# A change to a kernel

A Trainium2 kernel in raw Bass. Each change is traced through the code before it is run; then its result is given, and at the end why.

## The inputs

From the reference program:

~~~python
kernel_name = 'mk_gnn_resnorm_d1_gnn_r8_99b27d'
_drawn_inputs = setup_inputs
def setup_inputs(seed: int=0):
    np.random.seed(seed)
    _w = jnp.asarray
    def _rec_inputs():
        import jax
        import jax.numpy as jnp
        _gk = jax.random.key(seed)
        x = -0.0003713 + 1 * jax.random.normal(jax.random.fold_in(_gk, 1), (6250, 128), jnp.float32)
        _s = jax.random.randint(jax.random.fold_in(_gk, 2), (100000,), 0, 6250, jnp.int32)
        _d = jax.random.randint(jax.random.fold_in(_gk, 3), (100000,), 0, 6250, jnp.int32)
        _loop = jnp.arange(6250, dtype=jnp.int32)
        src = jnp.concatenate([_s, _d, _loop])
        dst = jnp.concatenate([_d, _s, _loop])
        _o = jnp.argsort(dst, stable=True)
        src = src[_o]
        dst = dst[_o]
        edge_attr_128 = 5.93493e-05 + 1.00006 * jax.random.normal(jax.random.fold_in(_gk, 11), (206250, 128), jnp.float32)
        return (x, src, dst, edge_attr_128)
    x, src, dst, edge_attr_128 = _rec_inputs()
    def _L0_gnn_setup():
        import jax, jax.numpy as jnp
        import numpy as np
        N_NODES = 12500
        N_EDGES = 75000
        HIDDEN = 128
        key = jax.random.key(seed)
        ks = jax.random.split(key, 12)
        s = 0.05
        x = jax.random.normal(ks[0], (N_NODES, HIDDEN), dtype=jnp.float32)
        edge_index = jax.random.randint(ks[1], (2, N_EDGES), 0, N_NODES, dtype=jnp.int64)
        edge_features = jax.random.normal(ks[2], (N_EDGES, HIDDEN), dtype=jnp.float32)
        global_feat = jax.random.normal(ks[3], (1, HIDDEN), dtype=jnp.float32)
        W_c = jax.random.normal(ks[4], (3 * HIDDEN, HIDDEN), dtype=jnp.float32) * s
        b_c = jnp.zeros((HIDDEN,), dtype=jnp.float32)
        W1 = jax.random.normal(ks[5], (HIDDEN, HIDDEN), dtype=jnp.float32) * s
        b1 = jnp.zeros((HIDDEN,), dtype=jnp.float32)
        W2 = jax.random.normal(ks[6], (HIDDEN, HIDDEN), dtype=jnp.float32) * s
        b2 = jnp.zeros((HIDDEN,), dtype=jnp.float32)
        W3 = jax.random.normal(ks[7], (HIDDEN, HIDDEN), dtype=jnp.float32) * s
        b3 = jnp.zeros((HIDDEN,), dtype=jnp.float32)
        return {'x': x, 'edge_index': edge_index, 'edge_features': edge_features, 'global_feat': global_feat, 'W_c': W_c, 'b_c': b_c, 'W1': W1, 'b1': b1, 'W2': W2, 'b2': b2, 'W3': W3, 'b3': b3}
    _L0_gnn_all = _L0_gnn_setup()
    _L0_gnn_in = {k: v for k, v in _L0_gnn_all.items() if k in ('global_feat', 'W_c', 'b_c', 'W1', 'b1', 'W2', 'b2', 'W3', 'b3')}
    del _L0_gnn_all
    return {'x': x, 'src': src, 'dst': dst, 'edge_attr_128': edge_attr_128, 'L0_gnn_global_feat': _L0_gnn_in['global_feat'], 'L0_gnn_W_c': _L0_gnn_in['W_c'], 'L0_gnn_b_c': _L0_gnn_in['b_c'], 'L0_gnn_W1': _L0_gnn_in['W1'], 'L0_gnn_b1': _L0_gnn_in['b1'], 'L0_gnn_W2': _L0_gnn_in['W2'], 'L0_gnn_b2': _L0_gnn_in['b2'], 'L0_gnn_W3': _L0_gnn_in['W3'], 'L0_gnn_b3': _L0_gnn_in['b3']}
def setup_inputs(seed=0):
    import zlib
    import numpy as np
    out = dict(_drawn_inputs(seed))
    spreads = {'L0_gnn_b_c': (0.0, 0.8),
     'L0_gnn_b1': (0.0, 0.8),
     'L0_gnn_b2': (0.0, 0.303),
     'L0_gnn_b3': (0.0, 0.1)}
    factors = {}
    for name, (base, spread) in spreads.items():
        noise = np.random.default_rng([zlib.crc32(name.encode()), seed]).standard_normal(out[name].shape)
        drawn = base * np.exp(spread * noise) if base else spread * noise
        out[name] = jnp.asarray(drawn.astype(out[name].dtype))
    for name, factor in factors.items():
        out[name] = (out[name] * factor).astype(out[name].dtype)
    return out
~~~

## The kernel

This version passes the check below. Parts that the changes do not touch are left out, as marked.

~~~python
import concourse.bass as bass
from concourse import mybir
from contextlib import ExitStack
def gnn_edge_sum_mlp_layernorm(nc, x, xT, src, feats, glob, W_c, b_c, W1, b1, W2, b2, W3, b3, out):
    fp32, bf16, i32 = mybir.dt.float32, mybir.dt.bfloat16, mybir.dt.int32
    ALU = mybir.AluOpType
    ACT = mybir.ActivationFunctionType
    P = 128
    N, D = x.shape
    E = src.shape[0]
    COLS = E // P
    REST = E - COLS * P
    TILES = COLS + 1
    QUAD = 4
# ... lines 15 to 30 stand in the diff
    src_v = src[0:COLS * P].rearrange("(p t) -> p t", t=COLS)
    tables = [nc.dram_tensor(f"node_table{k}", (ROWS, D), fp32, kind="Internal").ap() for k in range(TABLES)]
    tables_v = [t.rearrange("(p t) f -> p (t f)", t=NT) for t in tables]
    x_v = x.rearrange("(p t) f -> p (t f)", t=NT)
    out_v = out.rearrange("(p t) f -> p (t f)", t=NT)
    ctx = ExitStack()
    with ctx:
        def sb(name, shape, dt=fp32):
            return ctx.enter_context(nc.sbuf_tensor(name, shape, dt))
        def sem(name):
            return ctx.enter_context(nc.semaphore(name))
# ... lines 42 to 48 stand in the diff
        parts = sb("parts", [P, 2, 3, GROUP * D], bf16)
        rest = sb("rest", [P, 2, GROUP * D])
        same = sb("same", [P, 2, QUAD * P], bf16)
# ... lines 52 to 58 stand in the diff
        spare_f = sb("spare_f", [P, 1])
        power_i = sb("power_i", [P, 1], i32)
        power = power_i[:, :].bitcast(fp32)
        power16 = sb("power16", [P, 1], bf16)
        limit = sb("limit", [P, 1])
        wc = sb("wc", [P, 3, D])
        w1 = sb("w1", [P, D])
        w2 = sb("w2", [P, D])
        w3 = sb("w3", [P, D])
        wcT = sb("wcT", [P, 2, D])
        wxa = sb("wxa", [P, 2, D])
        col_glob = sb("col_glob", [P, 1])
        col_bc = sb("col_bc", [P, 1])
        col_b1 = sb("col_b1", [P, 1])
        col_b2 = sb("col_b2", [P, 1])
        const_c = sb("const_c", [P, 1])
        const_1 = sb("const_1", [P, 1])
        b3row = sb("b3row", [1, D])
        b3all = sb("b3all", [P, D])
# ... lines 78 to 91 stand in the diff
        logv = sb("logv", [P, 2, CH])
        guess = sb("guess", [P, 2, CH])
        newt = sb("newt", [P, 2, 3, CH])
        TSLOTS = 4
        assert 2 * TABLES * CH * D == SLOTS * GROUP * D and 4 * CH * D == 2 * GROUP * D
        tab = [buf[:, 2 * h:2 * h + 2, :].rearrange("p a (k n) -> p (a k) n", k=2)
               for buf in (rows, feat) for h in range(2)]
        HSLOTS = 4
        parts_f = parts[:, :, :, :].rearrange("p s j n -> p (s j n)").bitcast(fp32)
# ... lines 101 to 107 stand in the diff
        pads_set = sem("pads_set")
        consts_a = sem("consts_a")
        consts_set = sem("consts_set")
        spare_set = sem("spare_set")
# ... lines 112 to 125 stand in the diff
        rows_ready = sem("rows_ready")
        moved_ready = sem("moved_ready")
        index_ready = sem("index_ready")
        weights_loaded = sem("weights_loaded")
        x_loaded = sem("x_loaded")
        turned_w = sem("turned_w")
        turned_w_copied = sem("turned_w_copied")
        const_c_done = sem("const_c_done")
        const_c_ready = sem("const_c_ready")
        folded = sem("folded")
        folded_ready = sem("folded_ready")
        const_1_done = sem("const_1_done")
        const_1_ready = sem("const_1_ready")
        b3_spread = sem("b3_spread")
        b3_ready = sem("b3_ready")
# ... lines 141 to 144 left out
        aggT_ready = sem("aggT_ready")
# ... lines 146 to 153 left out
        newt_b = sem("newt_b")
        newt_c = sem("newt_c")
        rstd_ready = sem("rstd_ready")
        normed = sem("normed")
        out_sent = sem("out_sent")
        feats_loaded = [sem(f"feats_loaded{s}") for s in range(SLOTS)]
        part_zeroed = [sem(f"part_zeroed{n}") for n in range(2)]
        table_settled = [sem(f"table_settled{k}") for k in range(TABLES)]
        tab_loaded = [sem(f"tab_loaded{s}") for s in range(TSLOTS)]
        lin_done = [sem(f"lin{n}_done") for n in (1, 2)]
        abs_done = [sem(f"abs{n}_done") for n in (1, 2)]
        exp_done = [sem(f"exp{n}_done") for n in (1, 2)]
        log_done = [sem(f"log{n}_done") for n in (1, 2)]
        hidden = [sem(f"hidden{n}_ready") for n in (1, 2)]
# ... lines 168 to 182 stand in the diff
            return isinstance(i, int) and (i, s) == (BODIES, len(TAIL) - 1)
        def scatters(k, i, t):
            if isinstance(i, int) and i == 0:
                return ORDER[:t].count(k)
            return i * (SLOTS * GROUP // TABLES) + (t + TABLES - 1 - k) // TABLES
        def scattered_before(eng, i, s):
            if isinstance(i, int) and i == 0:
                return
            for k in range(TABLES):
                if isinstance(i, int) and i == 1:
                    wait(eng, table_settled[k], ORDER[:(s + 1) * GROUP].count(k) * 16)
                else:
                    eng.wait_ge(table_settled[k], groups(i, s + 1 - SLOTS, GROUP // TABLES * 16))
        ZC = 10
        WRITES = NT // ZC
        def zeroed(eng, n):
            eng.wait_ge(part_zeroed[n % 2], (n // 2 + 1) * 16)
        block = ctx.enter_context(nc.Block())
        @block.sync
        def _(sp):
            sp.dma_start(ids_i[:, 0:COLS], src_v).then_inc(ids_loaded, 16)
            sp.wait_ge(pads_set, 1)
# ... lines 205 to 242 stand in the diff
            def store(c):
                t0, nt = chunks[c]
                sp.wait_ge(normed, t0 + nt)
                for a, b in ((0, 112), (112, NP_)):
                    sp.dma_start(out_v[a:b, t0 * D:(t0 + nt) * D], xn[a:b, t0 * D:(t0 + nt) * D])\
                      .then_inc(out_sent, 16)
            for c, (t0, nt) in enumerate(chunks):
                wait(sp, half_ready, 2 * (c + 1 - TSLOTS))
# ... lines 251 to 256 stand in the diff
                store(c)
            sp.wait_ge(out_sent, 32 * NCH)
        @block.gpsimd
        def _(pool):
            pool.iota(ids_i[:, COLS:PADDED], [[0, PADDED - COLS]], base=N, channel_multiplier=1)\
                .then_inc(pads_set, 1)
            pool.iota(spare_i[:, :], [[0, 1]], base=N, channel_multiplier=1).then_inc(consts_a, 1)
# ... lines 264 to 273 stand in the diff
                    for t in range(q * QUAD, (q + 1) * QUAD):
                        n = s * GROUP + t
                        first = isinstance(i, int) and i == 0
                        k = ORDER[n] if first else n % TABLES
                        if first and ORDER.index(k) == n:
                            zeroed(pool, (k + 1) * WRITES - 2)
                            zeroed(pool, (k + 1) * WRITES - 1)
                        wait(pool, table_settled[k], scatters(k, i, n) * 16)
                        if not isinstance(i, int):
                            pool.nop(nofuse=True)
                        pool.indirect_dma_start(
                            tables[k], bass.IndirectOffsetOnAxis(ap=index[:, s, t:t + 1], axis=0),
                            rows[:, s, t * D:(t + 1) * D], None, compute_op=ALU.add)\
                            .then_inc(table_settled[k], 16)
# ... lines 288 to 294 stand in the diff
                                       tab[c % TSLOTS][:, 2 * h + 1, 0:nt * D], ALU.add).then_inc(half_ready, 1)
            def normalise(c):
                t0, nt = chunks[c]
                pool.wait_ge(shift_ready, c + 1)
                for t in range(nt):
                    part = xn[:, (t0 + t) * D:(t0 + t + 1) * D]
                    pool.tensor_scalar(part, part, newt[0:NP_, c % 2, 2, t:t + 1], newt[0:NP_, c % 2, 1, t:t + 1],
                                       ALU.mult, ALU.add).then_inc(normed, 1)
            for step in range(-2, NCH + 5):
                if 0 <= step + 2 < NCH:
                    add_tables(step + 2)
                if step >= 5:
# ... lines 307 to 313 stand in the diff
            dve.tensor_copy(spare_f[:, :], spare_i[:, :]).then_inc(spare_set, 1)
            dve.tensor_scalar(limit[:, :], power, 2.5, None, ALU.mult).then_inc(spare_set, 1)
            dve.wait_ge(consts_set, 1)
            dve.tensor_copy(ident16[:, :], ident[:, :]).then_inc(ident_cast, 1)
            dve.tensor_copy(power16[:, :], power).then_inc(ident_cast, 1)
# ... lines 319 to 334 stand in the diff
                dve.tensor_tensor(rest[:, s % 2, 0:n], feat[:, s % SLOTS, 0:n], parts[:, s % 2, 0, 0:n],
                                  ALU.subtract).then_inc(rest_ready, 1)
            def split_low(i, s, n):
                dve.wait_ge(mid_ready, groups(i, s + 1))
                dve.tensor_tensor(parts[:, s % 2, 2, 0:n], rest[:, s % 2, 0:n], parts[:, s % 2, 1, 0:n],
                                  ALU.subtract).then_inc(low_ready, 1)
            def compare(i, s, q):
                dve.wait_ge(ids_spread, groups(i, s, QG) + (q + 1))
# ... lines 343 to 353 stand in the diff
                scattered_before(dve, i, s)
# ... lines 355 to 380 stand in the diff
               .then_inc(xb_ready, 1)
            def copy_sums(c):
# ... lines 383 to 389 stand in the diff
                dve.scalar_tensor_tensor(act_h[:, layer, c % 2, 0:n], act_z[:, layer, c % 2, 0:n], 0.0,
                                         act_a[:, layer, c % 2, 0:n], ALU.max, ALU.add).then_inc(hidden[layer], 1)
            def residual(c):
                t0, nt = chunks[c]
                part = xn[:, t0 * D:(t0 + nt) * D]
                dve.wait_ge(lin3_done, c + 1)
                if c == 0:
                    dve.wait_ge(xb_ready, 1)
                dve.tensor_tensor(part, part, ps[0:NP_, LIN3 + c % 2, 0:nt * D], ALU.add).then_inc(resid_done, 1)
            def statistics(c):
                t0, nt = chunks[c]
                dve.wait_ge(resid_done, c + 1)
                for t in range(nt):
                    dve.bn_stats(stats[0:NP_, c % 2, t, :], xn[:, (t0 + t) * D:(t0 + t + 1) * D])\
                       .then_inc(stats_done, 1)
                for t in range(nt):
                    dve.wait_ge(stats_done, t0 + t + 1)
                    dve.bn_aggr(mv[0:NP_, c % 2, t, :], stats[0:NP_, c % 2, t, :]).then_inc(aggr_done, 1)
                dve.wait_ge(aggr_done, t0 + nt)
                dve.tensor_scalar(var[0:NP_, c % 2, 0:nt], mv[0:NP_, c % 2, 0:nt, 1], EPS, None, ALU.add)\
                   .then_inc(var_ready, 1)
            def rstd(c):
                t0, nt = chunks[c]
                s = c % 2
                r0, v = guess[0:NP_, s, 0:nt], var[0:NP_, s, 0:nt]
                sq, br, r = (newt[0:NP_, s, j, 0:nt] for j in range(3))
                dve.wait_ge(guess_ready, c + 1)
                if c >= 2:
                    dve.wait_ge(normed, sum(n for _, n in chunks[:c - 1]))
# ... lines 419 to 422 left out
                dve.tensor_scalar(sq, br, -0.5, 1.5, ALU.mult, ALU.add).then_inc(newt_c, 1)
# ... lines 424 to 426 left out
                dve.scalar_tensor_tensor(br, mv[0:NP_, s, 0:nt, 0], -1.0, r, ALU.mult, ALU.mult)\
                   .then_inc(shift_ready, 1)
            for step in range(NCH + 4):
                for lag, part in ((0, copy_sums), (3, residual), (1, lambda c: softplus(0, c)), (3, statistics),
                                  (2, lambda c: softplus(1, c)), (4, rstd)):
                    if 0 <= step - lag < NCH:
                        part(step - lag)
        @block.scalar
        def _(act):
            act.preload_act_table_set("natural_log_exp_and_others")
            act.dma_start(wc[:, :, :], W_c.rearrange("(c k) m -> k c m", c=3)).then_inc(weights_loaded, 16)
            for w_sb, w in ((w1, W1), (w2, W2), (w3, W3)):
                act.dma_start(w_sb[:, :], w).then_inc(weights_loaded, 16)
            for c_sb, v in ((col_glob, glob.rearrange("a k -> (a k)")), (col_bc, b_c), (col_b1, b1), (col_b2, b2)):
# ... lines 441 to 447 stand in the diff
                act.wait_ge(rest_ready, groups(i, s + 1))
                act.activation(parts[:, s % 2, 1, 0:n], rest[:, s % 2, 0:n], ACT.Copy).then_inc(mid_ready, 1)
            def copy_rows(i, s, q):
# ... lines 451 to 457 stand in the diff
                    split_top(i, s + 1, n)
                scattered_before(act, i, s)
                copy_rows(i, s, 0)
                if not is_last(i, s):
# ... lines 462 to 467 stand in the diff
            act.wait_ge(turned_w, 1)
            act.activation(wcT[:, :, :], ps[:, 5, 0:2 * D], ACT.Copy).then_inc(turned_w_copied, 1)
            act.wait_ge(const_c_done, 1)
            act.activation(const_c[:, :], ps[:, 6, 0:1], ACT.Identity, bias=col_bc[:, :]).then_inc(const_c_ready, 1)
            act.wait_ge(b3_spread, 1)
            act.activation(b3all[:, :], ps[:, 7, 0:D], ACT.Copy).then_inc(b3_ready, 1)
            act.wait_ge(folded, 1)
            act.activation(wxa[:, :, :], ps[:, 5, 2 * D:4 * D], ACT.Copy).then_inc(folded_ready, 1)
            act.wait_ge(const_1_done, 1)
            act.activation(const_1[:, :], ps[:, 6, 1:2], ACT.Identity, bias=col_b1[:, :]).then_inc(const_1_ready, 1)
            act.wait_ge(const_1_ready, 1)
            def log1p_exp(layer, c):
                n = chunks[c][1] * NP_
                a = act_a[:, layer, c % 2, 0:n]
                act.wait_ge(lin_done[layer], c + 1)
                wait(act, hidden[layer], c - 1)
                z = ps[:, (LIN1, LIN2)[layer] + c % 2, 0:n]
                bias = (const_1, col_b2)[layer]
                act.activation(act_z[:, layer, c % 2, 0:n], z, ACT.Identity, bias=bias[:, :])
# ... lines 487 to 491 left out
            def guess_rstd(c):
                nt = chunks[c][1]
                act.wait_ge(var_ready, c + 1)
                act.activation(logv[0:NP_, c % 2, 0:nt], var[0:NP_, c % 2, 0:nt], ACT.Ln).then_inc(logv_done, 1)
                act.wait_ge(logv_done, c + 1)
                wait(act, shift_ready, c - 1)
                act.activation(guess[0:NP_, c % 2, 0:nt], logv[0:NP_, c % 2, 0:nt], ACT.Exp, scale=-0.5)\
                   .then_inc(guess_ready, 1)
            for step in range(NCH + 4):
                if 0 <= step - 1 < NCH:
                    log1p_exp(0, step - 1)
                if 0 <= step - 2 < NCH:
                    log1p_exp(1, step - 2)
                if 0 <= step - 4 < NCH:
                    guess_rstd(step - 4)
        @block.tensor
        def _(pe):
            def spread(i, s, q):
                if q == 0:
                    pe.wait_ge(codes_staged, groups(i, s + 1))
                for t in range(QUAD):
                    mm = pe.matmul(ps[:, SPREAD + q, t * P:(t + 1) * P],
# ... lines 514 to 520 stand in the diff
                    wait(pe, rows_ready, groups(i, s - 1, QG) + (q + 1))
                    for t in range(QUAD):
                        j = q * QUAD + t
                        matrix = same[:, q, t * P:(t + 1) * P]
                        for part in range(3):
                            pe.matmul(ps[:, SUMS + q, t * D:(t + 1) * D], matrix,
                                      parts[:, s % 2, part, j * D:(j + 1) * D], start=(part == 0), stop=(part == 2))
                        mm = pe.matmul(ps[:, COUNTS, s * GROUP + j:s * GROUP + j + 1], matrix, power16[:, :],
                                       start=True, stop=True)
# ... lines 530 to 535 stand in the diff
            over_groups(pe, sum_group)
            pe.wait_ge(weights_loaded, 16 * 9)
            pe.wait_ge(ones_set, 2)
            for part in range(2):
                mm = pe.matmul(ps[:, 5, part * D:(part + 1) * D], wc[:, part, :], ident[:, :], start=True, stop=True)
            mm.then_inc(turned_w, 1)
            pe.matmul(ps[:, 6, 0:1], wc[:, 2, :], col_glob[:, :], start=True, stop=True).then_inc(const_c_done, 1)
            pe.matmul(ps[:, 7, 0:D], ones[:, :], b3row[:, :], start=True, stop=True).then_inc(b3_spread, 1)
            pe.wait_ge(turned_w_copied, 1)
            for part in range(2):
                mm = pe.matmul(ps[:, 5, (2 + part) * D:(3 + part) * D], wcT[:, part, :], w1[:, :],
                               start=True, stop=True)
            mm.then_inc(folded, 1)
            pe.wait_ge(const_c_ready, 1)
            pe.matmul(ps[:, 6, 1:2], w1[:, :], const_c[:, :], start=True, stop=True).then_inc(const_1_done, 1)
            def turn(c):
                pe.wait_ge(half_ready, 2 * (c + 1))
                wait(pe, aggT_ready, c - 1)
                for t in range(chunks[c][1]):
                    for h in range(2):
                        mm = pe.matmul(ps[:, TURN + c % 2, t * NP_:(t + 1) * NP_],
                                       half[c % HSLOTS][0:NP_, h, t * D:(t + 1) * D], ident[0:NP_, 0:NP_],
                                       start=(h == 0), stop=(h == 1))
                mm.then_inc(turned, 1)
            def linear1(c):
                t0, nt = chunks[c]
                out1 = ps[:, LIN1 + c % 2, 0:nt * NP_]
# ... lines 563 to 569 stand in the diff
                pe.matmul(out1, wxa[:, 1, :], aggT[:, c % 2, 0:nt * NP_], start=False, stop=True)\
                  .then_inc(lin_done[0], 1)
            def linear2(c):
                n = chunks[c][1] * NP_
                pe.wait_ge(hidden[0], c + 1)
                wait(pe, abs_done[1], c - 1)
                pe.matmul(ps[:, LIN2 + c % 2, 0:n], w2[:, :], act_h[:, 0, c % 2, 0:n], start=True, stop=True)\
                  .then_inc(lin_done[1], 1)
            def linear3(c):
                pe.wait_ge(hidden[1], c + 1)
                wait(pe, resid_done, c - 1)
                for t in range(chunks[c][1]):
                    mm = pe.matmul(ps[0:NP_, LIN3 + c % 2, t * D:(t + 1) * D],
                                   act_h[:, 1, c % 2, t * NP_:(t + 1) * NP_], w3[:, :], start=True, stop=True)
                mm.then_inc(lin3_done, 1)
            for step in range(NCH + 3):
                for lag, part in enumerate((turn, linear1, linear2, linear3)):
                    if 0 <= step - lag < NCH:
                        part(step - lag)
def kernel(**inputs):
# ... lines 590 to 594 left out
    given = {
        "x": inputs["x"],
        "xT": np.asarray(inputs["x"]).reshape(125, 50, 128).transpose(2, 1, 0).reshape(128, 6250),
        "src": inputs["src"], "feats": inputs["edge_attr_128"],
# ... lines 599 to 611 left out
~~~

## The check

Each version is built for the chip and then run in the instruction-level simulator with its race detector on. The run must end, and the outputs must be finite and agree with the reference within bounds. A version can fail by a data race, a semaphore race, a deadlock, NaN or inf, wrong values, a read of memory that it has not written, or a refusal by the build. The simulator fills memory that was never written with NaN and refuses most reads of bytes that still belong to an earlier tile.

## Change 1, to the kernel above

~~~diff
--- before.py
+++ after.py
@@ -15,16 +15,29 @@
     GROUP = 8
     QG = GROUP // QUAD
     SLOTS = 4
-    BODIES = TILES // (SLOTS * GROUP)
-    LEFT = TILES - BODIES * SLOTS * GROUP
+    BATCHES = 4
+    SPANS = 11
+    SPAN = -(-N // SPANS)
+    HALVES = (SPAN - SPAN // 2, SPAN // 2)
+    PIECE = 3
+    BATCH = SPANS * PIECE
+    DENSE = BATCHES * BATCH
+    BLOCKS = (6, 6, 6, 5, 5, 5)
+    assert sum(BLOCKS) == BATCH and DENSE < COLS
+    BODIES = (TILES - DENSE) // (SLOTS * GROUP)
+    LEFT = TILES - DENSE - BODIES * SLOTS * GROUP
     TAIL = [min(GROUP, LEFT - t) // QUAD for t in range(0, LEFT, GROUP)]
-    PADDED = (BODIES * SLOTS + len(TAIL)) * GROUP
+    AHEAD = 2
+    assert BODIES == AHEAD + BATCHES * SPANS
+    PADDED = DENSE + (BODIES * SLOTS + 2) * GROUP
+    EARLY = {(0, 0): [0], (0, 1): [1], (0, 2): [2], (0, 3): [3],
+             (1, 0): [4, 5], (1, 1): [6, 7], (1, 2): [8, 9], (1, 3): [10]}
     TABLES = 4
     ORDER = [0, 0, 0, 0, 1, 0, 1, 0, 1, 2, 0, 1, 2, 0, 1, 2, 3, 1, 2, 3, 1, 2, 3, 2, 3, 1, 3, 2, 3, 2, 3, 3]
     NP_ = 125
     NT = N // NP_
     ROWS = P * NT
-    assert NP_ * NT == N and ROWS >= N + P and LEFT % QUAD == 0 and QG == 2 and len(TAIL) == 2
+    assert NP_ * NT == N and ROWS >= N + P and LEFT % QUAD == 0 and QG == 2 and len(TAIL) >= 1
     assert len(ORDER) == SLOTS * GROUP and all(ORDER.count(k) == len(ORDER) // TABLES for k in range(TABLES))
     EPS = 1e-5
     feats_v = feats[0:COLS * P, :].rearrange("(p t) f -> p (t f)", t=COLS)
@@ -42,7 +55,6 @@
         ids_i = sb("ids_i", [P, PADDED], i32)
         code_i = sb("code_i", [P, PADDED], mybir.dt.uint16)
         code16 = code_i[:, :].bitcast(mybir.dt.float16)
-        code_f = sb("code_f", [P, PADDED])
         to_spare = sb("to_spare", [P, PADDED])
         code_now = sb("code_now", [P, SLOTS, GROUP], mybir.dt.float16)
         feat = sb("feat", [P, SLOTS, GROUP * D])
@@ -52,7 +64,16 @@
         rows = sb("rows", [P, SLOTS, GROUP * D])
         moved = sb("moved", [P, SLOTS, GROUP])
         index = sb("index", [P, SLOTS, GROUP], i32)
-        zeros = sb("zeros", [P, 10 * D])
+        splits = sb("splits", [P, 2, 3, BATCH * D], bf16)
+        dfeat = sb("dfeat", [P, PIECE * D])
+        drest = sb("drest", [P, PIECE * D])
+        away = sb("away", [P, 2, BATCH])
+        SPAN2 = SPAN + SPAN % 2
+        steps = sb("steps", [P, SPAN2], mybir.dt.float16)
+        hot = sb("hot", [P, 2, max(BLOCKS), SPAN2], bf16)
+        sums = sb("sums", [P, SPANS * SPAN])
+        zeros = sums[:, 0:10 * D]
+        zero_tile = sb("zero_tile", [P, D])
         ident = sb("ident", [P, P])
         ident16 = sb("ident16", [P, P], mybir.dt.float16)
         spare_i = sb("spare_i", [P, 1], i32)
@@ -78,14 +99,15 @@
         ones = sb("ones", [1, P])
         eps = sb("eps", [P, 1])
         xn = sb("xn", [NP_, NT * D])
-        xt = sb("xt", [P, NT * NP_])
         CH = 4
         chunks = [(c, min(CH, NT - c)) for c in range(0, NT, CH)]
         NCH = len(chunks)
         aggT = sb("aggT", [P, 2, CH * NP_])
-        act_a = sb("act_a", [P, 2, 2, CH * NP_])
-        act_z = sb("act_z", [P, 2, 2, CH * NP_])
-        act_h = sb("act_h", [P, 2, 2, CH * NP_])
+        late = splits[:, :, :, :].rearrange("p b j n -> p (b j n)").bitcast(fp32)
+        xt = late[:, 0:N]
+        act_a, act_z, act_h = (
+            late[:, N + n * 4 * CH * NP_:N + (n + 1) * 4 * CH * NP_].rearrange("p (l s n) -> p l s n", l=2, s=2)
+            for n in range(3))
         stats = sb("stats", [P, 2, CH, 6])
         mv = sb("mv", [P, 2, CH, 2])
         var = sb("var", [P, 2, CH])
@@ -101,7 +123,7 @@
         half = [rest[:, h, :].rearrange("p (h n) -> p h n", h=2) for h in range(2)] \
             + [parts_f[:, h * 2 * CH * D:(h + 1) * 2 * CH * D].rearrange("p (h n) -> p h n", h=2) for h in range(2)]
         ps = ctx.enter_context(nc.psum_tensor("ps", [P, 8, 512], fp32))
-        SPREAD, SUMS, COUNTS = 0, 2, 4
+        SPREAD, SUMS, COUNTS, SPANBANK = 0, 2, 4, 5
         TURN, LIN1, LIN2, LIN3 = 0, 2, 4, 6
         zeros_set = sem("zeros_set")
         ones_set = sem("ones_set")
@@ -112,14 +134,23 @@
         ident_cast = sem("ident_cast")
         ids_loaded = sem("ids_loaded")
         codes_made = sem("codes_made")
-        codes_read = sem("codes_read")
         codes_staged = sem("codes_staged")
         spare_made = sem("spare_made")
         top_ready = sem("top_ready")
         rest_ready = sem("rest_ready")
         mid_ready = sem("mid_ready")
         low_ready = sem("low_ready")
-        rest_zeroed = sem("rest_zeroed")
+        short_loaded = sem("short_loaded")
+        dfeat_loaded = sem("dfeat_loaded")
+        dtop_ready = sem("dtop_ready")
+        drest_ready = sem("drest_ready")
+        dmid_ready = sem("dmid_ready")
+        dlow_ready = sem("dlow_ready")
+        steps_set = sem("steps_set")
+        away_ready = sem("away_ready")
+        hot_made = sem("hot_made")
+        hot_free = sem("hot_free")
+        flushed = sem("flushed")
         ids_spread = sem("ids_spread")
         same_ready = sem("same_ready")
         summed = sem("summed")
@@ -168,15 +199,25 @@
         def wait(eng, s, value):
             if not isinstance(value, int) or value > 0:
                 eng.wait_ge(s, value)
-        def over_groups(eng, do):
-            for i in range(2):
+        def over_groups(eng, do, before_batch=lambda b: None):
+            for i in range(AHEAD):
                 for s in range(SLOTS):
-                    do(i, s, QG)
-            with eng.Fori(2, BODIES) as i:
-                for s in range(SLOTS):
-                    do(i, s, QG)
+                    do(i, s, QG, None)
+            for b in range(BATCHES):
+                before_batch(b)
+                with eng.Fori(0, SPANS) as c:
+                    for s in range(SLOTS):
+                        do(c + (AHEAD + b * SPANS), s, QG, (b, c))
             for s, quads in enumerate(TAIL):
-                do(BODIES, s, quads)
+                do(BODIES, s, quads, None)
+        def pieces(i, s, dense):
+            if dense is None:
+                return [(n, 0, n) for n in EARLY.get((i, s), [])]
+            b, c = dense
+            return [(c + (b + 1) * SPANS, b + 1, c)] if s == 1 and b + 1 < BATCHES else []
+        def block_of(s, q):
+            n = s * QG + q
+            return n if n < len(BLOCKS) else None
         def groups(i, s, per=1):
             return i * (SLOTS * per) + s * per
         def is_last(i, s):
@@ -205,38 +246,51 @@
             sp.dma_start(ids_i[0:REST, COLS:TILES], src[COLS * P:E].rearrange("(p t) -> p t", t=1))\
               .then_inc(ids_loaded, 16)
             def load(i, s):
-                sp.dma_start(feat[:, s, :], feats_v[:, bass.ds(groups(i, s, GROUP * D), GROUP * D)])\
+                sp.dma_start(feat[:, s, :], feats_v[:, bass.ds(groups(i, s, GROUP * D) + DENSE * D, GROUP * D)])\
                   .then_inc(feats_loaded[s], 16)
+            def load_piece(n):
+                wait(sp, drest_ready, n)
+                sp.dma_start(dfeat[:, :], feats_v[:, bass.ds(n * (PIECE * D), PIECE * D)])\
+                  .then_inc(dfeat_loaded, 16)
             def load_x(t):
                 sp.dma_start(xn[:, bass.ds(t * D, D)], x_v[:, bass.ds(t * D, D)]).then_inc(x_loaded, 16)
-                sp.dma_start(xt[:, bass.ds(t * NP_, NP_)], xT[:, bass.ds(t * NP_, NP_)]).then_inc(x_loaded, 16)
             load(0, 0)
             load(0, 1)
-            sp.wait_ge(zeros_set, 1)
+            sp.wait_ge(zeros_set, 2)
             for n in range(TABLES * WRITES):
                 k, j = divmod(n, WRITES)
                 if n >= 2:
                     zeroed(sp, n - 2)
-                sp.dma_start(tables_v[k][:, j * ZC * D:(j + 1) * ZC * D], zeros[:, :])\
+                sp.dma_start(tables_v[k][:, j * ZC * D:(j + 1) * ZC * D], zeros)\
                   .then_inc(part_zeroed[n % 2], 16)
                 if n in (0, 2):
                     load(0, 2 + n // 2)
-            load_x(0)
-            assert BODIES == NT
-            with sp.Fori(1, BODIES) as i:
-                load_x(i)
+            load_piece(0)
+            def load_body(i, spare_time):
                 for s in range(SLOTS):
                     sp.wait_ge(rest_ready, groups(i, s + 1 - SLOTS))
                     load(i, s)
+                    spare_time(s)
+            load_body(1, lambda s: [load_piece(n) for n in EARLY.get((0, s + 1), [])])
+            load_body(2, lambda s: [load_piece(n) for n in EARLY.get((1, s), [])])
+            for t in range(NT - (BODIES - 3)):
+                load_x(t)
+            with sp.Fori(0, (BATCHES - 1) * SPANS) as m:
+                load_body(m + 3, lambda s: load_piece(m + SPANS) if s == 0 else None)
+                load_x(m + (NT - (BODIES - 3)))
+            with sp.Fori(3 + (BATCHES - 1) * SPANS, BODIES) as i:
+                load_body(i, lambda s: None)
+                load_x(i + (NT - BODIES))
             for s, quads in enumerate(TAIL):
                 sp.wait_ge(rest_ready, groups(BODIES, s + 1 - SLOTS))
                 if not is_last(BODIES, s):
                     load(BODIES, s)
             n = (TAIL[-1] * QUAD - 1) * D
-            at = groups(BODIES, s, GROUP * D)
+            at = groups(BODIES, s, GROUP * D) + DENSE * D
+            sp.dma_start(feat[0:REST, s, n:n + D], feats[COLS * P:E, :]).then_inc(short_loaded, 16)
+            sp.dma_start(feat[REST:P, s, n:n + D], zero_tile[REST:P, :]).then_inc(short_loaded, 16)
+            sp.wait_ge(short_loaded, 32)
             sp.dma_start(feat[:, s, 0:n], feats_v[:, at:at + n]).then_inc(feats_loaded[s], 16)
-            sp.wait_ge(rest_zeroed, 1)
-            sp.dma_start(feat[0:REST, s, n:n + D], feats[COLS * P:E, :]).then_inc(feats_loaded[s], 16)
             for k in range(TABLES):
                 sp.wait_ge(table_settled[k], TILES // TABLES * 16)
             STORE_LAG = 9
@@ -251,6 +305,8 @@
                 for k in range(TABLES):
                     sp.dma_start(tab[c % TSLOTS][:, k, 0:nt * D], tables_v[k][:, t0 * D:(t0 + nt) * D])\
                       .then_inc(tab_loaded[c % TSLOTS], 16)
+                sp.dma_start(xt[:, t0 * NP_:(t0 + nt) * NP_], xT[:, t0 * NP_:(t0 + nt) * NP_])\
+                  .then_inc(tab_loaded[c % TSLOTS], 16)
                 if c >= STORE_LAG:
                     store(c - STORE_LAG)
             for c in range(NCH - STORE_LAG, NCH):
@@ -264,10 +320,12 @@
             pool.iota(power_i[:, :], [[0, 1]], base=(127 + 60) << 23, channel_multiplier=-(1 << 23))\
                 .then_inc(consts_a, 1)
             pool.memset(ident[:, :], 0.0).then_inc(consts_a, 1)
+            pool.iota(steps[:, :], [[1, SPAN2]], base=0, channel_multiplier=0,
+                      allow_small_or_imprecise_dtypes=True).then_inc(steps_set, 1)
             pool.wait_ge(consts_a, 3)
             pool.affine_select(out=ident[:, :], in_=ident[:, :], compare_op=ALU.not_equal, fill=1.0, base=0,
                                pattern=[[-1, P]], channel_multiplier=1).then_inc(consts_set, 1)
-            def scatter(i, s, quads):
+            def scatter(i, s, quads, dense):
                 pool.wait_ge(index_ready, groups(i, s + 1))
                 for q in range(quads):
                     pool.wait_ge(rows_ready, groups(i, s, QG) + (q + 1))
@@ -288,7 +346,7 @@
             over_groups(pool, scatter)
             def add_tables(c):
                 nt = chunks[c][1]
-                pool.wait_ge(tab_loaded[c % TSLOTS], 16 * TABLES * (c // TSLOTS + 1))
+                pool.wait_ge(tab_loaded[c % TSLOTS], 16 * (TABLES + 1) * (c // TSLOTS + 1))
                 wait(pool, turned, c + 1 - HSLOTS)
                 for h in range(2):
                     pool.tensor_tensor(half[c % HSLOTS][:, h, 0:nt * D], tab[c % TSLOTS][:, 2 * h, 0:nt * D],
@@ -307,7 +365,8 @@
                     normalise(step - 5)
         @block.vector
         def _(dve):
-            dve.memset(zeros[:, :], 0.0).then_inc(zeros_set, 1)
+            dve.memset(zeros, 0.0).then_inc(zeros_set, 1)
+            dve.memset(zero_tile[:, :], 0.0).then_inc(zeros_set, 1)
             dve.memset(ones[:, :], 1.0).then_inc(ones_set, 1)
             dve.memset(eps[:, :], EPS).then_inc(ones_set, 1)
             dve.wait_ge(consts_a, 3)
@@ -319,16 +378,14 @@
             dve.wait_ge(ids_loaded, 32)
             dve.tensor_scalar(code_i[:, :], ids_i[:, :], 1024.0, None, ALU.add).then_inc(codes_made, 1)
             def stage(i, s):
-                dve.tensor_copy(code_now[:, s % SLOTS, :], code16[:, bass.ds(groups(i, s, GROUP), GROUP)])\
+                dve.tensor_copy(code_now[:, s % SLOTS, :], code16[:, bass.ds(groups(i, s, GROUP) + DENSE, GROUP)])\
                    .then_inc(codes_staged, 1)
             dve.wait_ge(codes_made, 1)
             stage(0, 0)
             stage(0, 1)
-            dve.tensor_copy(code_f[:, :], code16).then_inc(codes_read, 1)
             dve.wait_ge(spare_set, 2)
             dve.tensor_scalar(to_spare[:, :], ids_i[:, :], -1.0, spare_f[:, :], ALU.mult, ALU.add)\
                .then_inc(spare_made, 1)
-            dve.wait_ge(codes_read, 1)
             dve.wait_ge(spare_made, 1)
             def split_rest(i, s, n):
                 dve.wait_ge(top_ready, groups(i, s + 1))
@@ -343,11 +400,11 @@
                 dve.tensor_tensor(
                     same[:, q, :].rearrange("p (t e) -> p t e", t=QUAD),
                     ps[:, SPREAD + q, :].rearrange("p (t e) -> p t e", t=QUAD),
-                    code_f[:, bass.ds(groups(i, s, GROUP) + q * QUAD, QUAD)].unsqueeze(2).to_broadcast([P, QUAD, P]),
+                    code16[:, bass.ds(groups(i, s, GROUP) + (DENSE + q * QUAD), QUAD)].unsqueeze(2).to_broadcast([P, QUAD, P]),
                     ALU.is_equal).then_inc(same_ready, 1)
             def number(i, s, quads):
                 n = quads * QUAD
-                at = bass.ds(groups(i, s, GROUP), n)
+                at = bass.ds(groups(i, s, GROUP) + DENSE, n)
                 dve.wait_ge(summed, groups(i, s, QG) + quads)
                 dve.scalar_tensor_tensor(moved[:, s, 0:n], ps[:, COUNTS, s * GROUP:s * GROUP + n], limit[:, :],
                                          to_spare[:, at], ALU.is_ge, ALU.mult).then_inc(moved_ready, 1)
@@ -355,26 +412,56 @@
                 dve.wait_ge(moved_ready, groups(i, s + 1))
                 dve.tensor_tensor(index[:, s, 0:n], moved[:, s, 0:n], ids_i[:, at], ALU.add)\
                    .then_inc(index_ready, 1)
-            def mark(i, s, quads):
+            def split_pieces(todo):
+                for n, b, at in todo:
+                    into = bass.ds(at * (PIECE * D), PIECE * D)
+                    wait(dve, dlow_ready, n)
+                    dve.wait_ge(dtop_ready, n + 1)
+                    dve.tensor_tensor(drest[:, :], dfeat[:, :], splits[:, b % 2, 0, into], ALU.subtract)\
+                       .then_inc(drest_ready, 1)
+                    dve.wait_ge(dmid_ready, n + 1)
+                    dve.tensor_tensor(splits[:, b % 2, 2, into], drest[:, :], splits[:, b % 2, 1, into],
+                                      ALU.subtract).then_inc(dlow_ready, 1)
+            def mark_nodes(b, c, k):
+                dve.wait_ge(away_ready, c + (b * (SPANS + 1) + 1))
+                dve.wait_ge(hot_free, (c + b * SPANS) * len(BLOCKS) + (k + 1))
+                for u in range(BLOCKS[k]):
+                    n = sum(BLOCKS[:k]) + u
+                    last = dve.tensor_scalar(hot[:, k % 2, u, :], steps[:, :], away[:, b % 2, n:n + 1], None,
+                                             ALU.is_equal)
+                last.then_inc(hot_made, 1)
+            def flush(b, c):
+                dve.wait_ge(hot_free, (c + b * SPANS) * len(BLOCKS) + (len(BLOCKS) + 2))
+                for h, n in enumerate(HALVES):
+                    into = sums[:, bass.ds(c * SPAN + h * HALVES[0], n)]
+                    if b == 0:
+                        dve.tensor_copy(into, ps[:, SPANBANK + h, 0:n]).then_inc(flushed, 1)
+                    else:
+                        dve.tensor_tensor(into, into, ps[:, SPANBANK + h, 0:n], ALU.add).then_inc(flushed, 1)
+                dve.tensor_scalar(away[:, b % 2, :], away[:, b % 2, :], float(-SPAN), None, ALU.add)\
+                   .then_inc(away_ready, 1)
+            def mark(i, s, quads, dense):
                 tail = isinstance(i, int) and i == BODIES
                 n = (TAIL[s + 1] * QUAD if tail and s + 1 < len(TAIL) else GROUP) * D
-                if tail and s == 0:
-                    end = TAIL[-1] * QUAD * D
-                    dve.memset(feat[:, len(TAIL) - 1, end - D:end], 0.0).then_inc(rest_zeroed, 1)
-                compare(i, s, 0)
-                if not tail:
-                    stage(i, s + 2)
-                if not is_last(i, s):
-                    split_rest(i, s + 1, n)
-                if quads > 1:
-                    compare(i, s, 1)
-                if not is_last(i, s):
-                    split_low(i, s + 1, n)
+                for q in range(quads):
+                    compare(i, s, q)
+                    if dense is not None and block_of(s, q) is not None:
+                        mark_nodes(*dense, block_of(s, q))
+                    if q == 0 and not tail:
+                        stage(i, s + 2)
+                    if not is_last(i, s):
+                        (split_rest if q == 0 else split_low)(i, s + 1, n)
                 number(i, s, quads)
+                split_pieces(pieces(i, s, dense))
+                if dense is not None and s == SLOTS - 1:
+                    flush(*dense)
+            def first_span(b):
+                dve.tensor_copy(away[:, b % 2, :], ids_i[:, b * BATCH:(b + 1) * BATCH]).then_inc(away_ready, 1)
             split_rest(0, 0, GROUP * D)
             split_low(0, 0, GROUP * D)
-            over_groups(dve, mark)
-            dve.wait_ge(x_loaded, 32 * NT)
+            dve.wait_ge(steps_set, 1)
+            over_groups(dve, mark, first_span)
+            dve.wait_ge(x_loaded, 16 * NT)
             dve.wait_ge(b3_ready, 1)
             x3 = xn[:, :].rearrange("p (t f) -> p t f", f=D)
             dve.tensor_tensor(x3, x3, b3all[0:NP_, :].unsqueeze(1).to_broadcast([NP_, NT, D]), ALU.add)\
@@ -383,7 +470,11 @@
                 n = chunks[c][1] * NP_
                 dve.wait_ge(turned, c + 1)
                 wait(dve, lin_done[0], c - 1)
-                dve.tensor_copy(aggT[:, c % 2, 0:n], ps[:, TURN + c % 2, 0:n]).then_inc(aggT_ready, 1)
+                t0, nt = chunks[c]
+                dve.tensor_tensor(aggT[:, c % 2, 0:n].rearrange("f (t p) -> f t p", p=NP_),
+                                  ps[:, TURN + c % 2, 0:n].rearrange("f (t p) -> f t p", p=NP_),
+                                  sums[:, 0:N].rearrange("f (p t) -> f t p", t=NT)[:, t0:t0 + nt, :],
+                                  ALU.add).then_inc(aggT_ready, 1)
             def softplus(layer, c):
                 n = chunks[c][1] * NP_
                 dve.wait_ge(log_done[layer], c + 1)
@@ -441,7 +532,7 @@
                 act.dma_start(c_sb[:, :], v.rearrange("(k a) -> k a", a=1)).then_inc(weights_loaded, 16)
             act.dma_start(b3row[:, :], b3.rearrange("(a k) -> a k", a=1)).then_inc(weights_loaded, 16)
             def split_top(i, s, n):
-                act.wait_ge(feats_loaded[s % SLOTS], (i + s // SLOTS) * 16 + (32 if is_last(i, s) else 16))
+                act.wait_ge(feats_loaded[s % SLOTS], (i + s // SLOTS) * 16 + 16)
                 wait(act, summed, groups(i, s - 1, QG))
                 act.activation(parts[:, s % 2, 0, 0:n], feat[:, s % SLOTS, 0:n], ACT.Copy).then_inc(top_ready, 1)
             def split_mid(i, s, n):
@@ -451,7 +542,16 @@
                 act.wait_ge(summed, groups(i, s, QG) + (q + 1))
                 act.activation(rows[:, s, q * QUAD * D:(q + 1) * QUAD * D], ps[:, SUMS + q, :],
                                ACT.Copy).then_inc(rows_ready, 1)
-            def move(i, s, quads):
+            def split_pieces(todo):
+                for n, b, at in todo:
+                    into = bass.ds(at * (PIECE * D), PIECE * D)
+                    act.wait_ge(dfeat_loaded, n * 16 + 16)
+                    if b >= 2:
+                        act.wait_ge(hot_free, (b - 1) * SPANS * len(BLOCKS) + 2)
+                    act.activation(splits[:, b % 2, 0, into], dfeat[:, :], ACT.Copy).then_inc(dtop_ready, 1)
+                    act.wait_ge(drest_ready, n + 1)
+                    act.activation(splits[:, b % 2, 1, into], drest[:, :], ACT.Copy).then_inc(dmid_ready, 1)
+            def move(i, s, quads, dense):
                 tail = isinstance(i, int) and i == BODIES
                 n = (TAIL[s + 1] * QUAD if tail and s + 1 < len(TAIL) else GROUP) * D
                 if not is_last(i, s):
@@ -462,6 +562,7 @@
                     split_mid(i, s + 1, n)
                 if quads > 1:
                     copy_rows(i, s, 1)
+                split_pieces(pieces(i, s, dense))
             split_top(0, 0, GROUP * D)
             split_mid(0, 0, GROUP * D)
             over_groups(act, move)
@@ -514,7 +615,19 @@
                                    code_now[:, s % SLOTS, q * QUAD + t:q * QUAD + t + 1].to_broadcast([P, P]),
                                    ident16[:, :], start=True, stop=True)
                 mm.then_inc(ids_spread, 1)
-            def sum_group(i, s, quads):
+            def sum_nodes(b, c, k):
+                if k == 0:
+                    pe.wait_ge(dlow_ready, (b + 1) * SPANS)
+                pe.wait_ge(hot_made, (c + b * SPANS) * len(BLOCKS) + (k + 1))
+                for u in range(BLOCKS[k]):
+                    n = sum(BLOCKS[:k]) + u
+                    for part in range(3):
+                        for h, w in enumerate(HALVES):
+                            mm = pe.matmul(ps[:, SPANBANK + h, 0:w], splits[:, b % 2, part, n * D:(n + 1) * D],
+                                           hot[:, k % 2, u, h * HALVES[0]:h * HALVES[0] + w],
+                                           start=(n == 0 and part == 0), stop=(n == BATCH - 1 and part == 2))
+                mm.then_inc(hot_free, 1)
+            def sum_group(i, s, quads, dense):
                 pe.wait_ge(low_ready, groups(i, s + 1))
                 for q in range(quads):
                     pe.wait_ge(same_ready, groups(i, s, QG) + (q + 1))
@@ -530,6 +643,9 @@
                     mm.then_inc(summed, 1)
                     if not is_last(i, s) and not (isinstance(i, int) and i == BODIES and q >= TAIL[s + 1]):
                         spread(i, s + 1, q)
+                    if dense is not None and block_of(s, q) is not None:
+                        sum_nodes(*dense, block_of(s, q))
+            pe.sem_inc(hot_free, 2)
             pe.wait_ge(ident_cast, 2)
             for q in range(QG):
                 spread(0, 0, q)
@@ -563,7 +679,6 @@
                 if c == 0:
                     pe.wait_ge(folded_ready, 1)
                     pe.wait_ge(const_1_ready, 1)
-                    pe.wait_ge(x_loaded, 32 * NT)
                 wait(pe, abs_done[0], c - 1)
                 pe.matmul(out1, wxa[:, 0, :], xt[:, t0 * NP_:(t0 + nt) * NP_], start=True, stop=False)
                 pe.wait_ge(aggT_ready, c + 1)
~~~

### Trace

1. The diff in order.
 - Constants: BATCHES, SPANS, SPAN, DENSE, BLOCKS, AHEAD, EARLY; BODIES and LEFT subtract DENSE; `len(TAIL) >= 1`.
 - SBUF: `code_f`, `zeros`, `xt` and the `act_*` buffers go; `splits`, `dfeat`, `drest`, `away`, `steps`, `hot`, `sums`, `zero_tile` come; `zeros` views `sums`; `xt` and `act_*` view `splits`.
 - PSUM: SPANBANK 5 (banks 5 and 6).
 - Semaphores: eleven added, `codes_read` and `rest_zeroed` removed.
 - `over_groups`, `pieces`, `block_of`.
 - SP: offset loads, piece loads, x loads, short tile, `xt` per chunk.
 - Pool: `steps` iota, `tab_loaded` count.
 - DVE: `code16` compare, `split_pieces`, `mark_nodes`, `flush`, `first_span`, `copy_sums` adds `sums`.
 - ACT: `split_pieces`, `feats_loaded` count.
 - PE: `sum_nodes`, `sem_inc(hot_free, 2)`, x wait dropped.

2. Numbers. N=6250, E=206250, COLS=1611, REST=42, TILES=1612. SPAN=569, HALVES=(285, 284), BATCH=33, DENSE=132. BODIES=1480//32=46 and LEFT=8, so TAIL=[2]. AHEAD + 44 = 46, so the assert holds. PADDED=132+186*8=1620. The furthest `stage` is (45,5): columns 132+185*8=1612 to 1620, inside PADDED.

3. Is there space? Added: splits 50688, dfeat and drest 3072, away 264, steps 1140, hot 13680, sums 25036, zero_tile 512, in all 94392 bytes. The kept buffers come to about 110 KB (xn 25600, feat and rows 32768, parts 12288, ids_i and to_spare 12960, rest 8192, the remainder small). The total is near 205000 against about 212992, so roughly 8 KB is left. The `late` view needs 6250+6000=12250 words of 12672. It fits.

4. Does `zeros` get overwritten by `flush` while table zeroing DMAs still read it? Pool runs `zeroed(pool, (k + 1) * WRITES - 2)` and the next one before each table's first scatter, so table 3's first scatter follows writes 18 and 19. DVE in body 1 waits on `table_settled[k]` through `scattered_before`; the first flush is in body 2. The chain closes it.

5. Is `hot` double buffering sound? `hot_free` starts at 2. Global block g waits for g+1, meaning g-1 blocks are done, so block g-2 has been read. `flush` waits 6*(span)+8, meaning all six blocks are done. The next span's `start=True` matmul waits `hot_made`, which DVE raises after `flush` and after waiting for the `away_ready` that follows it. Banks 5 and 6 are therefore not touched by two engines at once. Each half has its own bank, so `first_mm`, which the Trainium skill's PSUM page says clears the whole bank's bits, harms no other group. `away_ready`: 12 per batch, and the wait is c+12b+1. Consistent.

6. Do the pieces run dry or lock up? EARLY gives pieces 0 to 10 in bodies 0 and 1. SP issues piece 0 after zeroing, 1 to 3 during `load_body(1)`, and 4 to 10 during `load_body(2)`. Piece 4 waits `drest_ready` 4, reached in (0,3); `load(2,0)` waits `rest_ready` 5, reached in `mark(0,3)`. In the loop m=0, piece 11 follows `load(3,0)` and is consumed at body 2, s=1. The last trip, m=32, issues piece 43. PE at batch b waits `dlow_ready` 11(b+1): 11, 22, 33, 44, each made before batch b starts. ACT for b=2 waits `hot_free` 68, which is batch 0 complete. No cycle here.

7. x loads: NT-(BODIES-3)=7, then 33, then i=36..45 gives 10: 50 loads, matching `16 * NT`. Tail feature load: slot 0 has 46 earlier increments plus one, 752, and `split_top` waits 46*16+16=752. `short_loaded` 32 orders the two partial writes before it.

8. Does the end of the scatter phase agree with the new tile count? The scatter loop issues QUAD scatters for every q of `quads`, and each adds 16 to one `table_settled[k]`. Bodies 0 to 45 give 46*32=1472 and the tail gives 8: 1480 in all. Body 0's ORDER gives 8 to each table; later bodies use `n % TABLES`, 8 per table; the tail gives 2. Each table therefore ends at 8*46+2=370 increments, a value of 5920.

9. The SP line that follows the tail is unchanged: `sp.wait_ge(table_settled[k], TILES // TABLES * 16)`. TILES is still `COLS + 1` = 1612, since no hunk alters it. The wait is for 403*16=6448. Before the change all 1612 tiles were scattered, and 403 per table matched. Now 132 tiles go through `sums` and never through a table, and 132/4=33 is exactly the gap.

10. Could another increment close the gap? The zeroing DMAs raise `part_zeroed`, and table loads raise `tab_loaded`. The only printed `then_inc(table_settled[k], 16)` is the scatter's. The lines left out at 141 to 153 lie among semaphore declarations, and the others lie in the rstd, log1p and host parts. 5920 never reaches 6448.

11. Consequence: SP stops at k=0 and issues no table load, so `tab_loaded` stays 0. Pool waits in `add_tables(0)`, PE in `turn(0)` on `half_ready`, and DVE in `copy_sums(0)` on `turned`. Nothing else can move SP.

12. The other waits behave: `scattered_before` and `scatters` compute from i and count only scattered tiles. `away` is fp32 as a scalar pointer, `steps` holds 0..569 exactly in fp16, and the new matmuls use bf16 on both sides. No earlier race or refusal emerged. The SP wait is certain on every schedule, so the forecast is a run that reaches the end of the scatters and then hangs.

Verdict before the run: it deadlocks (chance of passing: 3 in 100).

### Result

The version deadlocked.

~~~text
DeadlockException: Deadlock detected!
simulate(): machine quiescent with 63 timeline(s) still parked — deadlock:
  core 0 I-1606: parked on SemWait { wait: SyncWait { sync_type: semaphore, id: 172, ant_name: Some("tab_loaded0"), wait_mode: sem_ge_imm, wait_value: Some(80), wait_reg: None }, receive_overhead_ns: 35 }
  core 0 I-259: parked on SemWait { wait: SyncWait { sync_type: semaphore, id: 168, ant_name: Some("table_settled0"), wait_mode: sem_ge_imm, wait_value: Some(6448), wait_reg: None }, receive_overhead_ns: 0 }
  core 0 I-3141: parked on SemWait { wait: SyncWait { sync_type: semaphore, id: 147, ant_name: Some("turned"), wait_mode: sem_ge_imm, wait_value: Some(1), wait_reg: None }, receive_overhead_ns: 7 }
[cut]
~~~

## Trying a fix

Step 9 found it: I-259 is SP parked on `table_settled0` at 6448, while step 8's count ends at 5920. Pool's `tab_loaded0` at 80 and DVE's `turned` at 1 are step 11's consequences; the rest of the list is cut. SP must count scattered tiles only, `TILES - DENSE`.

~~~diff
--- before.py
+++ after.py
@@ -293,5 +293,5 @@
             sp.dma_start(feat[:, s, 0:n], feats_v[:, at:at + n]).then_inc(feats_loaded[s], 16)
             for k in range(TABLES):
-                sp.wait_ge(table_settled[k], TILES // TABLES * 16)
+                sp.wait_ge(table_settled[k], (TILES - DENSE) // TABLES * 16)
             STORE_LAG = 9
             def store(c):
~~~

The wait becomes 1480 // 4 * 16 = 5920, each table's exact final count, so SP passes only after every scatter has landed. The last stage then runs for the first time: `xt` and `act_*` overwrite `splits`, and `copy_sums` adds `sums`. PE's last reads of `splits` precede the tail's `summed`, which leads through ACT and Pool to SP; `tab_loaded` counts five transfers per chunk. An unseen race or wrong sum remains the risk, a moderate one. Chance of passing: 86 in 100.

The patched version passed the check.

The pass confirms the cause: with 5920 in the wait, SP gets through and the last stage, unseen in the first run, ends without a reported race and with outputs within bounds; the patched version was not run on a chip. The patch cures the fault. SP still waits for every scatter into each table, so it gives up no order and no part of the change, and no other printed place carries the same slip.

## Why change 1 failed

A wait for at least a count returns only if the increments that the program makes can reach that count; the rule follows from how semaphores work, whatever the schedule. Before the change the line was protected by an equality: every tile was scattered, so the tile count was also the scatter count. The change broke that equality without touching the line. By the code's arithmetic a chip would hang too; the version was not run on one.

The trace in hindsight. The forecast of a deadlock was right, and steps 8 and 9 decided it. Step 10 rested partly on left-out lines, which it placed by their surroundings; the result agrees with it. Of step 11's chain, the printed waits bear out SP, Pool and DVE; PE's wait on `half_ready` is not in the printed list but follows from the code, since Pool raises `half_ready` only after the `tab_loaded0` wait at which it is parked. The patched version differs from the failing one only in this wait, so its pass shows that the space of step 3 and the ordering of steps 4 to 7 satisfied the checker; it settles nothing about the chip.

To carry over. When a change takes part of the work away from a counted path, recount each wait on that path's semaphores against the increments that remain, including waits in lines the diff does not touch.
